# A change to a kernel

A Trainium2 kernel in raw Bass. Each change is traced through the code before it is run; then its result is given, and at the end why.

## The inputs

From the reference program:

~~~python
kernel_name = 'mk_cond_resid_d1_seqx_r4_586c96'
~~~

The reference program's inputs, by name, type and shape:

~~~text
x: float32 [128, 64, 1024]
cond_512: float32 [128, 128]
L0_cond_weights: float32 [4, 64, 64, 3]
L0_cond_biases: float32 [4, 64]
L0_cond_mod_w: float32 [4, 64, 128]
L0_cond_mod_b: float32 [4, 64]
~~~

## The kernel

This version passes the check below.

~~~python
from contextlib import ExitStack
import concourse.bass as bass
from concourse import mybir
ALU = mybir.AluOpType
ACT = mybir.ActivationFunctionType
F32 = mybir.dt.float32
F32R = mybir.dt.float32r
B = 128
C = 64
NG = 8
NGR = B // NG
Q = 4
NQ = B // Q
EC = 32
K = 513
XR = 3
TR = 2
EPS = 1e-8 * (C * 9)
STAGE_A = [[(0, 0)], [(0, 1), (1, 0)], [(1, 1)]]
STAGE_B = [[0, 1], [0, 1, 2], [0, 1, 2], [2]]
PIECE_SLOT = [0, 0, 1, 2, 3, 4, 5]
def build(nc, xin, xe, l0, a2, b1, q3, ed, wt, mwt, bb, st, out):
    with ExitStack() as ctx:
        def sb(name, shape, dt=F32):
            return ctx.enter_context(nc.sbuf_tensor(name, shape, dt))
        def sem(name):
            return ctx.enter_context(nc.semaphore(name))
        X = sb("X", [128, XR, Q, K])
        T = sb("T", [128, TR, Q, K])
        xh = sb("xh", [128, 2, K + 1], F32R)
        xl = sb("xl", [128, 2, K + 1], F32R)
        zh = sb("zh", [128, 2, 516], F32R)
        zl = sb("zl", [128, 2, 516], F32R)
        Wh = sb("Wh", [128, 2, 4, NG, 2, C], F32R)
        Wl = sb("Wl", [128, 2, 4, NG, 2, C], F32R)
        GT = sb("GT", [128, 4, NG * C])
        Q2f = sb("Q2f", [128, 3, NG * C])
        Q2h = sb("Q2h", [128, 3, NG * C], F32R)
        Q2l = sb("Q2l", [128, 3, NG * C], F32R)
        Q3f = sb("Q3f", [128, 2, NG * C])
        Q3h = sb("Q3h", [128, 2, NG * C], F32R)
        Q3l = sb("Q3l", [128, 2, NG * C], F32R)
        L0f = sb("L0f", [128, 256])
        L0h = sb("L0h", [128, 256], F32R)
        L0l = sb("L0l", [128, 256], F32R)
        A2f = sb("A2f", [128, 256])
        A2h = sb("A2h", [128, 256], F32R)
        A2l = sb("A2l", [128, 256], F32R)
        B1h = sb("B1h", [128, 6, 2, C], F32R)
        B1l = sb("B1l", [128, 6, 2, C], F32R)
        q3s = sb("q3s", [128, 2, C])
        E = sb("E", [128, 4, 3, 128])
        MW = sb("MW", [128, 4, 128])
        ST = sb("ST", [128, B])
        BB = sb("BB", [128, 2, 4])
        S = sb("S", [128, 4, B])
        AA = sb("AA", [128, 4, B])
        DD = sb("DD", [128, 4, B])
        tmp = sb("tmp", [128, 4, B])
        WSQ = sb("WSQ", [64, 4, 128])
        WSM = sb("WSM", [64, 2, 128])
        D10 = sb("D10", [128, B])
        D10c = sb("D10c", [128, B])
        D21 = sb("D21", [128, B])
        D32 = sb("D32", [128, B])
        b0z = sb("b0z", [128, B])
        hb = sb("hb", [128, B])
        cv = sb("cv", [128, B])
        XE = sb("XE", [128, B, 7])
        XS = sb("XS", [128, EC, 7])
        ZE = sb("ZE", [128, EC, 6])
        Y = sb("Y", [128, EC, 10])
        Y1 = sb("Y1", [128, EC, 9])
        Y2 = sb("Y2", [128, EC, 8])
        U = sb("U", [128, EC, 8])
        HH = sb("HH", [128, EC, 8])
        XB = sb("XB", [128, EC, 5])
        EP = sb("EP", [128, B, 2])
        WT = T[0:64, 0].rearrange("p q k -> p (q k)")[:, 0:1536].rearrange("p (l t m) -> p l t m", l=4, t=3)
        SQ = T[0:64, 1].rearrange("p q k -> p (q k)")[:, 0:1536].rearrange("p (l t m) -> p l t m", l=4, t=3)
        b1s = GT[:, 0:3, :].rearrange("p v n -> p (v n)")[:, 0:13 * C].rearrange("p (s i) -> p s i", i=C)
        b1p = Q2f[:, :, :].rearrange("p v n -> p (v n)")
        RR = GT[:, 3, :].rearrange("p (l b) -> p l b", l=4)
        b1w = GT[:, 0:3, :].rearrange("p v n -> p (v n)")
        def psum(name):
            return ctx.enter_context(nc.psum_tensor(name, [128, 512], F32))
        pz = [psum("pz0"), psum("pz1")]
        po = [psum("po0"), psum("po1")]
        pc = [psum("pc0"), psum("pc1")]
        pe_ = psum("pe")
        ps = psum("ps")
        s_in = {n: sem("i_" + n) for n in ("mwt", "st", "bb", "wt", "q3", "a2", "l0", "b1", "ed", "xe")}
        s_x = [sem(f"x{i}") for i in range(XR)]
        s_st = [sem(f"st{i}") for i in range(TR)]
        s_wx, s_wc = sem("wx"), sem("wc")
        s_xh, s_xl, s_zh, s_zl = sem("xh"), sem("xl"), sem("zh"), sem("zl")
        s_z, s_o, s_t = sem("z"), sem("o"), sem("t")
        s_fin = sem("fin")
        s_c, s_ce = sem("c"), sem("ce")
        s_q3f, s_q3h, s_q3l = sem("q3f"), sem("q3h"), sem("q3l")
        s_q2h, s_q2l, s_wh, s_wl = sem("q2h"), sem("q2l"), sem("wh"), sem("wl")
        s_e, s_ed = sem("e"), sem("ed")
        s_pp, s_ch = sem("pp"), sem("ch")
        s_ms = sem("ms")
        s_sq = sem("sq")
        s_sc, s_wh0 = sem("sc"), sem("wh0")
        s_b1 = sem("b1")
        SC_SQ2, SC_A2, SC_WL, SC_SQ, SC_A, SC_D, SC_HB1, SC_HB2, SC_CV = range(1, 10)
        r32 = lambda ap: ap.bitcast(F32)
        def bc(ap, n):
            return ap.unsqueeze(2).to_broadcast([ap.shape[0], ap.shape[1], n])
        def split_mm(eng, o, wh_, wl_, rh, rl, first, last):
            eng.matmul(o, wh_, rh, start=first, stop=False)
            eng.matmul(o, wh_, rl, start=False, stop=False)
            return eng.matmul(o, wl_, rh, start=False, stop=last)
        gslice = lambda ap, g: ap[:, g * NG:(g + 1) * NG]
        g3 = lambda ap: ap.rearrange("p (b o) -> p b o", b=NG)
        groups_edge = {}
        for k in range(4):
            groups_edge[(0, (0, 1, 3, 4)[k])] = (0, k)
        for c in range(1, B // EC):
            for k in range(4):
                groups_edge[(EC // NG * c - 1, 2 * k)] = (c, k)
        block = ctx.enter_context(nc.Block())
        @block.sync
        def _(sp):
            for n, dst, src in (("mwt", MW[:], mwt.rearrange("p (l m) -> p l m", l=4)),
                                ("bb", BB[:], bb.rearrange("p (k l) -> p k l", k=2)),
                                ("b1", b1w[:, 0:19 * C], b1),
                                ("q3", q3s[:], q3.rearrange("p (k o) -> p k o", k=2))):
                sp.dma_start(dst, src).then_inc(s_in[n], 16)
            def load(n):
                if n >= XR:
                    sp.wait_ge(s_fin, n - XR + 1)
                sp.dma_start(X[:, n % XR], xin[n * Q:(n + 1) * Q].rearrange("b p k -> p b k")
                             ).then_inc(s_x[n % XR], 16)
            def store(n):
                if n < NQ - 1:
                    sp.wait_ge(s_fin, n + 1)
                    sp.dma_start(out[n * Q:(n + 1) * Q].rearrange("b p k -> p b k"), T[:, n % TR]
                                 ).then_inc(s_st[n % TR], 16)
                    return
                for j in range(Q):
                    sp.wait_ge(s_fin, n + 1 + j)
                    sp.dma_start(out[n * Q + j], T[:, n % TR, j, :]).then_inc(s_st[n % TR], 16)
            load(0)
            sp.dma_start(XE[:], xe).then_inc(s_in["xe"], 16)
            for n in range(1, XR):
                load(n)
            for n in range(NQ):
                store(n)
                if n + XR < NQ:
                    load(n + XR)
            for i in range(TR):
                sp.wait_ge(s_st[i], 16 * (len(range(i, NQ, TR)) + (Q - 1 if (NQ - 1) % TR == i else 0)))
        @block.tensor
        def _(pe):
            def conv_z(b):
                pe.wait_ge(s_xh, b + 1)
                pe.wait_ge(s_xl, b + 1)
                if b >= 2:
                    pe.wait_ge(s_zh, b - 1)
                    pe.wait_ge(s_zl, b - 1)
                for j in range(2):
                    m = split_mm(pe, pz[b % 2][:, :], L0h[:, 128 * j:128 * j + 128], L0l[:, 128 * j:128 * j + 128],
                                 xh[:, b % 2, j:j + 512], xl[:, b % 2, j:j + 512], j == 0, j == 1)
                m.then_inc(s_z, 1)
            def conv_o(b):
                g, i = divmod(b, NG)
                if i == 0:
                    pe.wait_ge(s_wh, 4 * (g + 1))
                    pe.wait_ge(s_wl, 4 * (g + 1))
                    pe.wait_ge(s_wx, 4 * (g + 1))
                    pe.wait_ge(s_wc, 4 * (g + 1))
                pe.wait_ge(s_zh, b + 1)
                pe.wait_ge(s_zl, b + 1)
                if b >= 2:
                    pe.wait_ge(s_t, b - 1)
                for j in range(4):
                    w = [t[:, g % 2, j, i].rearrange("p r o -> p (r o)") for t in (Wh, Wl)]
                    m = split_mm(pe, po[b % 2][:, :], w[0], w[1], zh[:, b % 2, j:j + 512], zl[:, b % 2, j:j + 512],
                                 j == 0, j == 3)
                m.then_inc(s_o, 1)
            def piece(g, k):
                n = 7 * g + k
                o = pc[n % 2][:, :]
                if n >= 2:
                    pe.wait_ge(s_ce, n - 1)
                if k == 0:
                    pe.wait_ge(s_q3h, g + 1)
                    pe.wait_ge(s_q3l, g + 1)
                if k < 3:
                    prods = STAGE_A[k]
                    for x, (p, d) in enumerate(prods):
                        m = split_mm(pe, o, A2h[:, 128 * d:128 * d + 128], A2l[:, 128 * d:128 * d + 128],
                                     Q3h[:, p, :], Q3l[:, p, :], x == 0, x == len(prods) - 1)
                else:
                    v = k - 3
                    need = 3 * g + STAGE_B[v][-1] + 1
                    pe.wait_ge(s_q2h, need)
                    pe.wait_ge(s_q2l, need)
                    for x, p in enumerate(STAGE_B[v]):
                        w = [t[:, 2 * v - p + 1].rearrange("p r i -> p (r i)") for t in (B1h, B1l)]
                        m = split_mm(pe, o, w[0], w[1],
                                     Q2h[:, p, :], Q2l[:, p, :], x == 0, x == len(STAGE_B[v]) - 1)
                m.then_inc(s_c, 1)
            def edge(c, k):
                pe.wait_ge(s_ed, 5 * c + k + 1)
                if k == 0:
                    for t in range(3):
                        m = pe.matmul(pe_[:, 0:5 * EC], E[:, 0, t, :], XS[:, :, t:t + 5], start=t == 0, stop=t == 2)
                elif k == 1:
                    pe.matmul(pe_[:, 0:5 * EC], E[:, 1, 0, :], ZE[:, :, 1:6], start=True, stop=False)
                    pe.matmul(pe_[:, 0:5 * EC], E[:, 1, 2, :], ZE[:, :, 0:5], start=False, stop=True)
                    m = pe.matmul(pe_[:, 5 * EC:9 * EC], E[:, 1, 1, :], ZE[:, :, 1:5], start=True, stop=True)
                elif k == 2:
                    for t in range(3):
                        m = pe.matmul(pe_[:, 0:6 * EC], E[:, 2, t, :], U[:, :, t:t + 6], start=t == 0, stop=t == 2)
                else:
                    for t in range(3):
                        m = pe.matmul(pe_[:, 0:2 * EC], E[:, 3, t, :], XB[:, :, t:t + 3:2], start=t == 0, stop=t == 2)
                m.then_inc(s_e, 1)
            for n in ("mwt", "st"):
                pe.wait_ge(s_in[n], 16)
            for l in range(4):
                m = pe.matmul(ps[:, l * 128:l * 128 + 128], MW[:, l, :], ST[:, :], start=True, stop=True)
            m.then_inc(s_pp, 1)
            pe.wait_ge(s_sc, SC_SQ2)
            pe.matmul(ps[:, 256:384], WSQ[:, 2, :], tmp[0:64, 2, :], start=True, stop=True).then_inc(s_pp, 1)
            pe.wait_ge(s_sc, SC_SQ)
            for l in (0, 1, 3):
                m = pe.matmul(ps[:, l * 128:l * 128 + 128], WSQ[:, l, :], tmp[0:64, l, :], start=True, stop=True)
            m.then_inc(s_pp, 1)
            pe.wait_ge(s_wh0, 2)
            piece(0, 0)
            piece(0, 1)
            conv_z(0)
            piece(0, 2)
            pe.wait_ge(s_b1, 7)
            pe.wait_ge(s_wh0, 4)
            piece(0, 3)
            pe.wait_ge(s_sc, SC_HB1)
            pe.matmul(ps[:, 0:128], WSM[:, 0, :], tmp[0:64, 0, :], start=True, stop=True).then_inc(s_pp, 1)
            piece(0, 4)
            pe.wait_ge(s_sc, SC_HB2)
            pe.matmul(ps[:, 128:256], WSM[:, 1, :], tmp[0:64, 1, :], start=True, stop=True).then_inc(s_pp, 1)
            for k in range(5, 7):
                piece(0, k)
            pe.wait_ge(s_in["ed"], 16)
            for b in range(B):
                g, i = divmod(b, NG)
                if b + 1 < B:
                    conv_z(b + 1)
                conv_o(b)
                if g + 1 < NGR:
                    for k in range(7):
                        if PIECE_SLOT[k] == i:
                            piece(g + 1, k)
                if (g, i) in groups_edge:
                    edge(*groups_edge[(g, i)])
        @block.scalar
        def _(act):
            for n, dst, src in (("st", ST[:], st),
                                ("wt", WT, wt.rearrange("p (l t m) -> p l t m", l=4, t=3)),
                                ("a2", A2f[:], a2), ("l0", L0f[:], l0),
                                ("ed", E[:], ed.rearrange("p (l t m) -> p l t m", l=4, t=3))):
                act.dma_start(dst, src).then_inc(s_in[n], 16)
            def x_high(b):
                n = b // Q
                if b % Q == 0:
                    act.wait_ge(s_x[n % XR], 16 * (n // XR + 1))
                if b >= 2:
                    act.wait_ge(s_z, b - 1)
                act.activation(xh[:, b % 2, 0:K], X[:, n % XR, b % Q, :], ACT.Identity,
                               scale=S[:, 0, b:b + 1]).then_inc(s_xh, 1)
            def z_high(b):
                act.wait_ge(s_z, b + 1)
                if b >= 2:
                    act.wait_ge(s_o, b - 1)
                act.activation(zh[:, b % 2, 1:513], pz[b % 2][:, :], ACT.Identity,
                               bias=b0z[:, b:b + 1]).then_inc(s_zh, 1)
            def t_out(b):
                n = b // Q
                act.wait_ge(s_o, b + 1)
                if b % Q == 0 and n >= TR:
                    act.wait_ge(s_st[n % TR], 16 * (n // TR))
                act.activation(T[:, n % TR, b % Q, 1:K], po[b % 2][:, :], ACT.Identity,
                               bias=cv[:, b:b + 1], scale=DD[:, 3, b:b + 1]).then_inc(s_t, 1)
            def q3_high(g):
                act.wait_ge(s_q3f, g + 1)
                if g:
                    act.wait_ge(s_c, 7 * (g - 1) + 3)
                act.copy(Q3h[:, :, :], Q3f[:, :, :]).then_inc(s_q3h, 1)
            def piece(g, k):
                act.wait_ge(s_ce, 7 * g + k + 1)
                if k < 3:
                    if g:
                        act.wait_ge(s_c, 7 * g)
                    act.copy(Q2h[:, k, :], Q2f[:, k, :]).then_inc(s_q2h, 1)
                else:
                    if g >= 2 and k == 3:
                        act.wait_ge(s_o, NG * (g - 1))
                    v, w = k - 3, Wh[:, g % 2]
                    act.copy(w[:, v, :, 0, :], g3(GT[:, v, :])).then_inc(s_wh, 1)
                    if v < 3:
                        act.copy(w[0:64, v + 1, :, 1, :], g3(GT[64:128, v, :]))
                    act.copy(w[64:128, v, :, 1, :], g3(GT[0:64, v, :])).then_inc(s_wx, 1)
            act.wait_ge(s_in["l0"], 16)
            act.copy(L0h[:], L0f[:]).then_inc(s_wh0, 1)
            act.wait_ge(s_in["a2"], 16)
            act.copy(A2h[:], A2f[:]).then_inc(s_wh0, 1)
            act.wait_ge(s_sc, SC_A2)
            act.activation(RR[:, 2, :], AA[:, 2, :], ACT.Sqrt).then_inc(s_sq, 1)
            act.wait_ge(s_ms, 1)
            x_high(0)
            q3_high(0)
            act.wait_ge(s_sc, SC_A)
            act.activation(RR[:, 0:2, :], AA[:, 0:2, :], ACT.Sqrt)
            act.activation(RR[:, 3, :], AA[:, 3, :], ACT.Sqrt).then_inc(s_sq, 1)
            piece(0, 0)
            piece(0, 1)
            act.wait_ge(s_b1, 6)
            for h in range(2):
                act.copy(B1h[:, :, h, :], b1s[:, 2 * h:2 * h + 11:2, :]).then_inc(s_wh0, 1)
            piece(0, 2)
            act.wait_ge(s_sc, SC_D)
            z_high(0)
            x_high(1)
            for k in range(3, 7):
                piece(0, k)
            q3_high(1)
            act.wait_ge(s_sc, SC_CV)
            for b in range(B):
                g, i = divmod(b, NG)
                if b + 2 < B:
                    x_high(b + 2)
                if b + 1 < B:
                    z_high(b + 1)
                if g + 1 < NGR:
                    for k in range(7):
                        if PIECE_SLOT[k] == i - 1:
                            piece(g + 1, k)
                t_out(b)
                if i == 4 and g + 2 < NGR:
                    q3_high(g + 2)
        @block.gpsimd
        def _(pool):
            for t in (zh, zl):
                pool.memset(r32(t[:, :, 0:1]), 0.0)
                pool.memset(r32(t[:, :, 513:516]), 0.0)
            for d in range(2):
                pool.memset(r32(Wh[0:64, d, 0, :, 1, :]), 0.0)
                pool.memset(r32(Wl[0:64, d, 0, :, 1, :]), 0.0)
            for t in (ZE, Y, U, HH):
                last = pool.memset(t[:], 0.0)
            last.then_inc(s_ms, 1)
            pool.wait_ge(s_in["b1"], 16)
            src, dst = b1w, b1p
            for x, n in enumerate(range(18, 12, -1)):
                pool.tensor_tensor(dst[:, 0:n * C], src[:, C:(n + 1) * C], src[:, 0:n * C], ALU.add
                                   ).then_inc(s_b1, 1)
                pool.wait_ge(s_b1, x + 1)
                src, dst = dst, src
            pool.wait_ge(s_wh0, 4)
            for h in range(2):
                m = pool.tensor_tensor(B1l[:, :, h, :], b1s[:, 2 * h:2 * h + 11:2, :], r32(B1h[:, :, h, :]),
                                       ALU.subtract)
            m.then_inc(s_b1, 1)
            def q3_full(g):
                pool.wait_ge(s_q3h, g)
                pool.wait_ge(s_q3l, g)
                for p in range(2):
                    m = pool.tensor_tensor(g3(Q3f[:, p, :]), q3s[:, p, :].unsqueeze(1).to_broadcast([128, NG, C]),
                                           bc(gslice(D32, g), C), ALU.mult)
                m.then_inc(s_q3f, 1)
            def q3_low(g):
                pool.wait_ge(s_q3h, g + 1)
                pool.tensor_tensor(Q3l[:, :, :], Q3f[:, :, :], r32(Q3h[:, :, :]), ALU.subtract).then_inc(s_q3l, 1)
            def piece(g, k):
                if k < 3:
                    pool.wait_ge(s_q2h, 3 * g + k + 1)
                    pool.tensor_tensor(Q2l[:, k, :], Q2f[:, k, :], r32(Q2h[:, k, :]), ALU.subtract
                                       ).then_inc(s_q2l, 1)
                else:
                    pool.wait_ge(s_wh, 4 * g + k - 2)
                    v, d = k - 3, g % 2
                    a, h = g3(GT[:, v, :]), r32(Wh[:, d, v, :, 0, :])
                    pool.tensor_tensor(Wl[:, d, v, :, 0, :], a, h, ALU.subtract).then_inc(s_wl, 1)
            for k in range(3, 7):
                piece(0, k)
            q3_full(1)
            q3_low(1)
            pool.wait_ge(s_sc, SC_CV)
            for j in range(TR):
                pool.memset(T[0:64, j, :, 0:1], 0.0)
            for b in range(B):
                g, i = divmod(b, NG)
                if g + 1 < NGR:
                    for k in range(7):
                        if PIECE_SLOT[k] == i - 1:
                            piece(g + 1, k)
                if g + 2 < NGR:
                    if i == 3:
                        q3_full(g + 2)
                    if i == 5:
                        q3_low(g + 2)
        @block.vector
        def _(dve):
            chain = [0]
            def link(ins):
                chain[0] += 1
                ins.then_inc(s_ch, 1)
                dve.wait_ge(s_ch, chain[0])
            def reached(ins):
                ins.then_inc(s_sc, 1)
            tt = dve.tensor_tensor
            bias = lambda l: BB[:, 0, l:l + 1]
            def x_low(b):
                dve.wait_ge(s_xh, b + 1)
                if b >= 2:
                    dve.wait_ge(s_z, b - 1)
                dve.scalar_tensor_tensor(out=xl[:, b % 2, 0:K], in0=X[:, b // Q % XR, b % Q, :],
                                         scalar=S[:, 0, b:b + 1], in1=r32(xh[:, b % 2, 0:K]),
                                         op0=ALU.mult, op1=ALU.subtract).then_inc(s_xl, 1)
            def z_low(b):
                dve.wait_ge(s_zh, b + 1)
                if b >= 2:
                    dve.wait_ge(s_o, b - 1)
                dve.scalar_tensor_tensor(out=zl[:, b % 2, 1:513], in0=pz[b % 2][:, :],
                                         scalar=b0z[:, b:b + 1], in1=r32(zh[:, b % 2, 1:513]),
                                         op0=ALU.add, op1=ALU.subtract).then_inc(s_zl, 1)
            def piece(g, k):
                n = 7 * g + k
                dve.wait_ge(s_c, n + 1)
                src = g3(pc[n % 2][:, :])
                if k < 3:
                    if g:
                        dve.wait_ge(s_q2h, 3 * (g - 1) + k + 1)
                        dve.wait_ge(s_q2l, 3 * (g - 1) + k + 1)
                    tt(g3(Q2f[:, k, :]), src, bc(gslice(D21, g), C), ALU.mult).then_inc(s_ce, 1)
                else:
                    if g:
                        dve.wait_ge(s_wx, 4 * (g - 1) + k - 2)
                        dve.wait_ge(s_wl, 4 * (g - 1) + k - 2)
                    tt(g3(GT[:, k - 3, :]), src, bc(gslice(D10c, g), C), ALU.mult).then_inc(s_ce, 1)
            def cross(g, v):
                w = Wl[:, g % 2]
                dve.wait_ge(s_wl, 4 * g + v + 1)
                if v < 3:
                    dve.tensor_copy(w[0:64, v + 1, :, 1, :], r32(w[64:128, v, :, 0, :]))
                dve.tensor_copy(w[64:128, v, :, 1, :], r32(w[0:64, v, :, 0, :])).then_inc(s_wc, 1)
            def finish(n):
                dve.wait_ge(s_t, Q * (n + 1))
                dve.wait_ge(s_ed, 5 * (n * Q // EC) + 5)
                e = EP[:, n * Q:(n + 1) * Q, :]
                dve.tensor_copy(T[64:128, n % TR, :, 0:512:511], e[64:128])
                link(dve.tensor_copy(T[0:64, n % TR, :, 1:513:511], e[0:64]))
                tt(T[:, n % TR], T[:, n % TR], X[:, n % XR], ALU.add).then_inc(s_fin, 1)
            def finish_last(j):
                n = NQ - 1
                b = n * Q + j
                t = T[:, n % TR, j, :]
                dve.wait_ge(s_t, b + 1)
                dve.wait_ge(s_ed, 5 * (b // EC) + 5)
                dve.tensor_copy(t[64:128, 0:512:511], EP[64:128, b, :])
                link(dve.tensor_copy(t[0:64, 1:513:511], EP[0:64, b, :]))
                tt(t, t, X[:, n % XR, j, :], ALU.add).then_inc(s_fin, 1)
            def edge_in(c):
                cs = slice(c * EC, (c + 1) * EC)
                tt(XS[:], XE[:, cs, :], bc(S[:, 0, cs], 7), ALU.mult).then_inc(s_ed, 1)
            def edge(c, k):
                cs = slice(c * EC, (c + 1) * EC)
                dve.wait_ge(s_e, 4 * c + k + 1)
                lo, hi = slice(0, 64), slice(64, 128)
                if k == 0:
                    v = Y1[:, :, 0:5]
                    link(tt(v, pe_[:, 0:5 * EC].rearrange("p (b n) -> p b n", n=5), bc(b0z[:, cs], 5), ALU.add))
                    tt(ZE[lo, :, 1:6], v[lo], bc(D10[lo, cs], 5), ALU.mult)
                    tt(ZE[hi, :, 0:5], v[hi], bc(D10[hi, cs], 5), ALU.mult).then_inc(s_ed, 1)
                elif k == 1:
                    v = Y1[:, :, :]
                    tt(v[:, :, 0:5], pe_[:, 0:5 * EC].rearrange("p (b n) -> p b n", n=5),
                       bc(S[:, 1, cs], 5), ALU.mult)
                    link(tt(v[:, :, 5:9], pe_[:, 5 * EC:9 * EC].rearrange("p (b n) -> p b n", n=4),
                            bc(S[:, 1, cs], 4), ALU.mult))
                    for h, o in ((lo, 1), (hi, 0)):
                        dve.tensor_scalar(Y[h, :, o:o + 9:2], v[h, :, 0:5], BB[h, 0, 1:2], None, ALU.add)
                        m = dve.tensor_scalar(Y[h, :, o + 1:o + 8:2], v[h, :, 5:9], BB[h, 0, 1:2], None, ALU.add)
                    link(m)
                    link(tt(Y1[:, :, 0:9], Y[:, :, 1:10], Y[:, :, 0:9], ALU.add))
                    link(tt(Y2[:, :, 0:8], Y1[:, :, 1:9], Y1[:, :, 0:8], ALU.add))
                    link(tt(Y1[:, :, 0:7], Y2[:, :, 1:8], Y2[:, :, 0:7], ALU.add))
                    for h, o in ((lo, 1), (hi, 0)):
                        m = dve.scalar_tensor_tensor(out=U[h, :, o:o + 7], in0=Y1[h, :, 0:7], scalar=0.25,
                                                     in1=bc(S[h, 2, cs], 7), op0=ALU.mult, op1=ALU.mult)
                    m.then_inc(s_ed, 1)
                elif k == 2:
                    v = Y1[:, :, 0:6]
                    link(tt(v, pe_[:, 0:6 * EC].rearrange("p (b n) -> p b n", n=6), bc(DD[:, 2, cs], 6), ALU.mult))
                    for h, o in ((lo, 2), (hi, 0)):
                        m = dve.tensor_scalar(HH[h, :, o:o + 6], v[h], BB[h, 0, 2:3], None, ALU.add)
                    link(m)
                    link(tt(Y1[:, :, 0:7], HH[:, :, 1:8], HH[:, :, 0:7], ALU.add))
                    link(tt(Y2[:, :, 0:6], Y1[:, :, 1:7], Y1[:, :, 0:6], ALU.add))
                    link(tt(Y1[:, :, 0:5], Y2[:, :, 1:6], Y2[:, :, 0:5], ALU.add))
                    dve.scalar_tensor_tensor(out=XB[:], in0=Y1[:, :, 0:5], scalar=0.125, in1=bc(S[:, 3, cs], 5),
                                             op0=ALU.mult, op1=ALU.mult).then_inc(s_ed, 1)
                else:
                    v = Y1[:, :, 0:2]
                    link(tt(v, pe_[:, 0:2 * EC].rearrange("p (b n) -> p b n", n=2), bc(DD[:, 3, cs], 2), ALU.mult))
                    for h, n in ((lo, 0), (hi, 1)):
                        dve.tensor_scalar(EP[hi, cs, n:n + 1], v[h, :, 0:1], BB[h, 0, 3:4], None, ALU.add)
                        m = dve.tensor_scalar(EP[lo, cs, n:n + 1], v[h, :, 1:2], BB[h, 0, 3:4], None, ALU.add)
                    m.then_inc(s_ed, 1)
            def newton(l):
                link(tt(tmp[:, l], RR[:, l], RR[:, l], ALU.mult))
                link(tt(tmp[:, l], tmp[:, l], AA[:, l], ALU.mult))
                link(dve.tensor_scalar(tmp[:, l], tmp[:, l], -0.5, 1.5, ALU.mult, ALU.add))
                link(tt(DD[:, l], tmp[:, l], RR[:, l], ALU.mult))
            psv = ps[:, :].rearrange("p (l b) -> p l b", l=4)
            dve.wait_ge(s_in["wt"], 16)
            link(tt(SQ[:, 2], WT[:, 2], WT[:, 2], ALU.mult))
            link(tt(WSQ[:, 2, :], SQ[:, 2, 0], SQ[:, 2, 1], ALU.add))
            tt(WSQ[:, 2, :], WSQ[:, 2, :], SQ[:, 2, 2], ALU.add)
            dve.wait_ge(s_in["bb"], 16)
            dve.wait_ge(s_pp, 1)
            link(tt(S[:], psv, bc(BB[:, 1, :], B), ALU.add))
            reached(tt(tmp[:, 2], S[:, 2], S[:, 2], ALU.mult))
            tt(SQ[:, 0:2], WT[:, 0:2], WT[:, 0:2], ALU.mult)
            dve.wait_ge(s_pp, 2)
            reached(dve.tensor_scalar(AA[:, 2], psv[:, 2], EPS, None, ALU.add))
            dve.wait_ge(s_wh0, 2)
            tt(L0l[:], L0f[:], r32(L0h[:]), ALU.subtract)
            reached(tt(A2l[:], A2f[:], r32(A2h[:]), ALU.subtract))
            dve.wait_ge(s_sq, 1)
            link(dve.reciprocal(RR[:, 2], RR[:, 2]))
            newton(2)
            link(tt(D32[:], DD[:, 2], S[:, 3], ALU.mult))
            dve.wait_ge(s_in["q3"], 16)
            for p in range(2):
                m = tt(g3(Q3f[:, p, :]), q3s[:, p, :].unsqueeze(1).to_broadcast([128, NG, C]),
                       bc(gslice(D32, 0), C), ALU.mult)
            m.then_inc(s_q3f, 1)
            link(tt(SQ[:, 3], WT[:, 3], WT[:, 3], ALU.mult))
            tt(WSQ[:, 0:2], SQ[:, 0:2, 0], SQ[:, 0:2, 1], ALU.add)
            link(tt(WSQ[:, 3], SQ[:, 3, 0], SQ[:, 3, 1], ALU.add))
            dve.wait_ge(s_q3h, 1)
            tt(Q3l[:, :, :], Q3f[:, :, :], r32(Q3h[:, :, :]), ALU.subtract).then_inc(s_q3l, 1)
            tt(WSQ[:, 0:2], WSQ[:, 0:2], SQ[:, 0:2, 2], ALU.add)
            tt(WSQ[:, 3], WSQ[:, 3], SQ[:, 3, 2], ALU.add)
            tt(tmp[:, 0:2], S[:, 0:2], S[:, 0:2], ALU.mult)
            tt(D21[:], S[:, 1], S[:, 2], ALU.mult)
            reached(tt(tmp[:, 3], S[:, 3], S[:, 3], ALU.mult))
            x_low(0)
            dve.wait_ge(s_pp, 3)
            dve.tensor_scalar(AA[:, 0:2], psv[:, 0:2], EPS, None, ALU.add)
            reached(dve.tensor_scalar(AA[:, 3], psv[:, 3], EPS, None, ALU.add))
            def q2_low(k):
                dve.wait_ge(s_q2h, k + 1)
                tt(Q2l[:, k, :], Q2f[:, k, :], r32(Q2h[:, k, :]), ALU.subtract).then_inc(s_q2l, 1)
            dve.wait_ge(s_b1, 6)
            piece(0, 0)
            dve.wait_ge(s_sq, 2)
            dve.reciprocal(RR[:, 0:2], RR[:, 0:2])
            q2_low(0)
            piece(0, 1)
            link(dve.reciprocal(RR[:, 3], RR[:, 3]))
            q2_low(1)
            piece(0, 2)
            link(tt(tmp[:], RR, RR, ALU.mult))
            q2_low(2)
            link(tt(tmp[:], tmp[:], AA[:], ALU.mult))
            link(dve.tensor_scalar(tmp[:], tmp[:], -0.5, 1.5, ALU.mult, ALU.add))
            tt(DD[:, 0:2], tmp[:, 0:2], RR[:, 0:2], ALU.mult)
            link(tt(DD[:, 3], tmp[:, 3], RR[:, 3], ALU.mult))
            link(dve.scalar_tensor_tensor(out=D10c[:], in0=DD[:, 0], scalar=1.0 / 32.0, in1=DD[:, 1],
                                          op0=ALU.mult, op1=ALU.mult))
            link(tt(b0z[:], AA[:, 0], DD[:, 0], ALU.mult))
            reached(dve.tensor_scalar(b0z[:], b0z[:], bias(0), None, ALU.mult))
            link(tt(WSM[:], WT[:, 2:4, 0], WT[:, 2:4, 1], ALU.add))
            tt(WSM[:], WSM[:], WT[:, 2:4, 2], ALU.add)
            reached(dve.tensor_scalar(tmp[:, 0, :], S[:, 2, :], bias(1), 2.0, ALU.mult, ALU.mult))
            dve.wait_ge(s_ms, 1)
            z_low(0)
            x_low(1)
            piece(0, 3)
            dve.wait_ge(s_pp, 4)
            link(tt(hb[:], ps[:, 0:128], DD[:, 2, :], ALU.mult))
            link(dve.tensor_scalar(hb[:], hb[:], bias(2), None, ALU.add))
            reached(tt(tmp[:, 1, :], hb[:], S[:, 3, :], ALU.mult))
            piece(0, 4)
            cross(0, 0)
            piece(0, 5)
            cross(0, 1)
            dve.wait_ge(s_pp, 5)
            link(tt(cv[:], ps[:, 128:256], DD[:, 3, :], ALU.mult))
            reached(dve.tensor_scalar(cv[:], cv[:], bias(3), None, ALU.add))
            piece(0, 6)
            cross(0, 2)
            cross(0, 3)
            tt(D10[:], DD[:, 0], DD[:, 1], ALU.mult)
            dve.wait_ge(s_in["xe"], 16)
            edge_in(0)
            for b in range(B + 1):
                g, i = divmod(b, NG)
                if b + 2 < B:
                    x_low(b + 2)
                if b + 1 < B:
                    z_low(b + 1)
                if g + 1 < NGR:
                    for k in range(7):
                        if PIECE_SLOT[k] == i - 1:
                            piece(g + 1, k)
                    for k in range(3, 7):
                        if PIECE_SLOT[k] == i - 2:
                            cross(g + 1, k - 3)
                pg, pi = divmod(b - 1, NG)
                if (pg, pi) in groups_edge:
                    c, k = groups_edge[(pg, pi)]
                    edge(c, k)
                    if k == 3 and c + 1 < B // EC:
                        edge_in(c + 1)
                if b == 6:
                    finish(0)
                elif b > 6 and b % Q == 0 and b < B:
                    finish(b // Q - 1)
                if b > B - Q:
                    finish_last(b - 1 - (B - Q))
def layouts(x, cond_512, w, bia, mw, mb):
    import numpy as np
    f = np.float32
    B, C, L = x.shape
    xp = np.zeros((B, C, L + 2), f); xp[:, :, 1:L + 1] = x
    xin = np.ascontiguousarray(xp.reshape(B, C, L // 2 + 1, 2).transpose(0, 3, 1, 2)).reshape(B, 128, L // 2 + 1)
    xe = np.concatenate([xp[:, :, 0:7], xp[:, :, L - 5:L + 2]], axis=1).transpose(1, 0, 2)
    l0 = np.zeros((2, C, 2, 2, C), f)
    for j in range(2):
        for r in range(2):
            for h in range(2):
                t = 2 * j + r - h
                if 0 <= t < 3: l0[r, :, j, h, :] = w[0, :, :, t].T
    a2 = np.zeros((2, C, 4, C), f)
    for s in range(4):
        for r in range(2):
            if 0 <= s - r < 3: a2[r, :, s, :] = w[2, :, :, s - r]
    b1 = np.zeros((2, C, 19, C), f)
    for s in range(-8, 11):
        for r in range(2):
            if 0 <= s - r < 3: b1[r, :, s + 8, :] = w[1, :, :, 2 - (s - r)].T
    q3 = np.zeros((2, C, 2, C), f)
    for p in range(2):
        for r in range(2):
            if 2 * p + r < 3: q3[r, :, p, :] = w[3, :, :, 2 * p + r].T
    ed = np.zeros((2, C, 4, 3, 2, C), f)
    for s in range(2):
        ed[s, :, :, :, s, :] = w.transpose(2, 0, 3, 1)
        ed[s, :, 1, :, s, :] = w[1].transpose(0, 2, 1)
    wt = w.transpose(2, 0, 3, 1)
    wt = np.stack([wt, wt], axis=3)
    mwt = np.stack([mw.transpose(2, 0, 1)] * 2, axis=2)
    bb = np.stack([bia.T, mb.T], axis=1)
    bb = np.concatenate([bb, bb], axis=0)
    out = dict(xin=xin, xe=xe, l0=l0.reshape(128, 256), a2=a2.reshape(128, 256), b1=b1.reshape(128, 19 * 64),
               q3=q3.reshape(128, 128), ed=ed.reshape(128, 12 * 128), wt=wt.reshape(64, 12 * 128),
               mwt=mwt.reshape(128, 512), bb=bb.reshape(128, 8), st=cond_512.T)
    return {k: np.ascontiguousarray(v) for k, v in out.items()}
_ORDER = ["xin", "xe", "l0", "a2", "b1", "q3", "ed", "wt", "mwt", "bb", "st"]
def kernel(x, cond_512, L0_cond_weights, L0_cond_biases, L0_cond_mod_w, L0_cond_mod_b):
    import numpy as np
    import concourse.bacc as bacc
    from concourse.bass_utils import run_bass_kernel_spmd
    d = layouts(*(np.asarray(a) for a in (x, cond_512, L0_cond_weights, L0_cond_biases, L0_cond_mod_w,
                                          L0_cond_mod_b)))
    d["xe"] = d["xe"].reshape(128, B, 7)
    nc = bacc.Bacc("TRN2", target_bir_lowering=False, num_devices=1)
    arrays = {f"in_{n}": d[n] for n in _ORDER}
    args = [nc.dram_tensor(f"in_{n}", d[n].shape, F32, kind="ExternalInput").ap() for n in _ORDER]
    out = nc.dram_tensor("out_0", (B, 128, K), F32, kind="ExternalOutput").ap()
    build(nc, *args, out)
    r = run_bass_kernel_spmd(nc, [arrays], core_ids=[0])
    o = r.results[0]["out_0"].reshape(B, 2, C, K).transpose(0, 2, 3, 1).reshape(B, C, 2 * K)
    return np.ascontiguousarray(o[:, :, 1:2 * K - 1])
~~~

## The check

Each version is built for the chip and then run in the instruction-level simulator with its race detector on. The run must end, and the outputs must be finite and agree with the reference within bounds. A version can fail by a data race, a semaphore race, a deadlock, NaN or inf, wrong values, a read of memory that it has not written, or a refusal by the build. The simulator fills memory that was never written with NaN and refuses most reads of bytes that still belong to an earlier tile.

## Change 1, to the kernel above

~~~diff
--- before.py
+++ after.py
@@ -105,7 +105,7 @@
         s_sq = sem("sq")
         s_sc, s_wh0 = sem("sc"), sem("wh0")
         s_b1 = sem("b1")
-        SC_SQ2, SC_A2, SC_WL, SC_SQ, SC_A, SC_D, SC_HB1, SC_HB2, SC_CV = range(1, 10)
+        SC_SQ2, SC_A2, SC_SQ, SC_WL, SC_A, SC_D, SC_HB1, SC_HB2, SC_CV = range(1, 10)
         r32 = lambda ap: ap.bitcast(F32)
         def bc(ap, n):
             return ap.unsqueeze(2).to_broadcast([ap.shape[0], ap.shape[1], n])
@@ -126,7 +126,7 @@
         def _(sp):
             for n, dst, src in (("mwt", MW[:], mwt.rearrange("p (l m) -> p l m", l=4)),
                                 ("bb", BB[:], bb.rearrange("p (k l) -> p k l", k=2)),
-                                ("b1", b1w[:, 0:19 * C], b1),
+                                ("b1", b1w[:, 0:13 * C], b1),
                                 ("q3", q3s[:], q3.rearrange("p (k o) -> p k o", k=2))):
                 sp.dma_start(dst, src).then_inc(s_in[n], 16)
             def load(n):
@@ -231,21 +231,18 @@
             for l in (0, 1, 3):
                 m = pe.matmul(ps[:, l * 128:l * 128 + 128], WSQ[:, l, :], tmp[0:64, l, :], start=True, stop=True)
             m.then_inc(s_pp, 1)
-            pe.wait_ge(s_wh0, 2)
+            pe.wait_ge(s_sc, SC_WL)
             piece(0, 0)
             piece(0, 1)
             conv_z(0)
             piece(0, 2)
             pe.wait_ge(s_b1, 7)
-            pe.wait_ge(s_wh0, 4)
-            piece(0, 3)
+            for k in range(3, 7):
+                piece(0, k)
             pe.wait_ge(s_sc, SC_HB1)
             pe.matmul(ps[:, 0:128], WSM[:, 0, :], tmp[0:64, 0, :], start=True, stop=True).then_inc(s_pp, 1)
-            piece(0, 4)
             pe.wait_ge(s_sc, SC_HB2)
             pe.matmul(ps[:, 128:256], WSM[:, 1, :], tmp[0:64, 1, :], start=True, stop=True).then_inc(s_pp, 1)
-            for k in range(5, 7):
-                piece(0, k)
             pe.wait_ge(s_in["ed"], 16)
             for b in range(B):
                 g, i = divmod(b, NG)
@@ -305,6 +302,9 @@
                     if v < 3:
                         act.copy(w[0:64, v + 1, :, 1, :], g3(GT[64:128, v, :]))
                     act.copy(w[64:128, v, :, 1, :], g3(GT[0:64, v, :])).then_inc(s_wx, 1)
+            act.wait_ge(s_in["wt"], 16)
+            act.activation(SQ[:, 0:2], WT[:, 0:2], ACT.Square)
+            act.activation(SQ[:, 3], WT[:, 3], ACT.Square).then_inc(s_sq, 1)
             act.wait_ge(s_in["l0"], 16)
             act.copy(L0h[:], L0f[:]).then_inc(s_wh0, 1)
             act.wait_ge(s_in["a2"], 16)
@@ -313,15 +313,15 @@
             act.activation(RR[:, 2, :], AA[:, 2, :], ACT.Sqrt).then_inc(s_sq, 1)
             act.wait_ge(s_ms, 1)
             x_high(0)
+            act.wait_ge(s_b1, 6)
+            for h in range(2):
+                act.copy(B1h[:, :, h, :], b1s[:, 2 * h:2 * h + 11:2, :]).then_inc(s_wh0, 1)
             q3_high(0)
             act.wait_ge(s_sc, SC_A)
             act.activation(RR[:, 0:2, :], AA[:, 0:2, :], ACT.Sqrt)
             act.activation(RR[:, 3, :], AA[:, 3, :], ACT.Sqrt).then_inc(s_sq, 1)
             piece(0, 0)
             piece(0, 1)
-            act.wait_ge(s_b1, 6)
-            for h in range(2):
-                act.copy(B1h[:, :, h, :], b1s[:, 2 * h:2 * h + 11:2, :]).then_inc(s_wh0, 1)
             piece(0, 2)
             act.wait_ge(s_sc, SC_D)
             z_high(0)
@@ -351,15 +351,17 @@
             for d in range(2):
                 pool.memset(r32(Wh[0:64, d, 0, :, 1, :]), 0.0)
                 pool.memset(r32(Wl[0:64, d, 0, :, 1, :]), 0.0)
+            pool.memset(b1p[:, 0:13 * C], 0.0)
             for t in (ZE, Y, U, HH):
                 last = pool.memset(t[:], 0.0)
             last.then_inc(s_ms, 1)
+            pool.wait_ge(s_ms, 1)
             pool.wait_ge(s_in["b1"], 16)
             src, dst = b1w, b1p
-            for x, n in enumerate(range(18, 12, -1)):
-                pool.tensor_tensor(dst[:, 0:n * C], src[:, C:(n + 1) * C], src[:, 0:n * C], ALU.add
-                                   ).then_inc(s_b1, 1)
-                pool.wait_ge(s_b1, x + 1)
+            for n in range(1, 7):
+                a, e = 2 * C, (6 + n) * C
+                pool.tensor_tensor(dst[:, a:e], src[:, a:e], src[:, a - C:e - C], ALU.add).then_inc(s_b1, 1)
+                pool.wait_ge(s_b1, n)
                 src, dst = dst, src
             pool.wait_ge(s_wh0, 4)
             for h in range(2):
@@ -386,7 +388,7 @@
                     v, d = k - 3, g % 2
                     a, h = g3(GT[:, v, :]), r32(Wh[:, d, v, :, 0, :])
                     pool.tensor_tensor(Wl[:, d, v, :, 0, :], a, h, ALU.subtract).then_inc(s_wl, 1)
-            for k in range(3, 7):
+            for k in range(7):
                 piece(0, k)
             q3_full(1)
             q3_low(1)
@@ -526,78 +528,71 @@
             dve.wait_ge(s_pp, 1)
             link(tt(S[:], psv, bc(BB[:, 1, :], B), ALU.add))
             reached(tt(tmp[:, 2], S[:, 2], S[:, 2], ALU.mult))
-            tt(SQ[:, 0:2], WT[:, 0:2], WT[:, 0:2], ALU.mult)
+            tt(tmp[:, 0:2], S[:, 0:2], S[:, 0:2], ALU.mult)
+            tt(tmp[:, 3], S[:, 3], S[:, 3], ALU.mult)
             dve.wait_ge(s_pp, 2)
             reached(dve.tensor_scalar(AA[:, 2], psv[:, 2], EPS, None, ALU.add))
-            dve.wait_ge(s_wh0, 2)
-            tt(L0l[:], L0f[:], r32(L0h[:]), ALU.subtract)
-            reached(tt(A2l[:], A2f[:], r32(A2h[:]), ALU.subtract))
             dve.wait_ge(s_sq, 1)
+            tt(WSQ[:, 0:2], SQ[:, 0:2, 0], SQ[:, 0:2, 1], ALU.add)
+            link(tt(WSQ[:, 3], SQ[:, 3, 0], SQ[:, 3, 1], ALU.add))
+            tt(WSQ[:, 0:2], WSQ[:, 0:2], SQ[:, 0:2, 2], ALU.add)
+            reached(tt(WSQ[:, 3], WSQ[:, 3], SQ[:, 3, 2], ALU.add))
+            dve.wait_ge(s_sq, 2)
             link(dve.reciprocal(RR[:, 2], RR[:, 2]))
-            newton(2)
+            newton(slice(2, 3))
             link(tt(D32[:], DD[:, 2], S[:, 3], ALU.mult))
             dve.wait_ge(s_in["q3"], 16)
             for p in range(2):
                 m = tt(g3(Q3f[:, p, :]), q3s[:, p, :].unsqueeze(1).to_broadcast([128, NG, C]),
                        bc(gslice(D32, 0), C), ALU.mult)
             m.then_inc(s_q3f, 1)
-            link(tt(SQ[:, 3], WT[:, 3], WT[:, 3], ALU.mult))
-            tt(WSQ[:, 0:2], SQ[:, 0:2, 0], SQ[:, 0:2, 1], ALU.add)
-            link(tt(WSQ[:, 3], SQ[:, 3, 0], SQ[:, 3, 1], ALU.add))
-            dve.wait_ge(s_q3h, 1)
-            tt(Q3l[:, :, :], Q3f[:, :, :], r32(Q3h[:, :, :]), ALU.subtract).then_inc(s_q3l, 1)
-            tt(WSQ[:, 0:2], WSQ[:, 0:2], SQ[:, 0:2, 2], ALU.add)
-            tt(WSQ[:, 3], WSQ[:, 3], SQ[:, 3, 2], ALU.add)
-            tt(tmp[:, 0:2], S[:, 0:2], S[:, 0:2], ALU.mult)
-            tt(D21[:], S[:, 1], S[:, 2], ALU.mult)
-            reached(tt(tmp[:, 3], S[:, 3], S[:, 3], ALU.mult))
-            x_low(0)
+            dve.wait_ge(s_wh0, 2)
+            tt(L0l[:], L0f[:], r32(L0h[:]), ALU.subtract)
+            reached(tt(A2l[:], A2f[:], r32(A2h[:]), ALU.subtract))
             dve.wait_ge(s_pp, 3)
             dve.tensor_scalar(AA[:, 0:2], psv[:, 0:2], EPS, None, ALU.add)
             reached(dve.tensor_scalar(AA[:, 3], psv[:, 3], EPS, None, ALU.add))
-            def q2_low(k):
-                dve.wait_ge(s_q2h, k + 1)
-                tt(Q2l[:, k, :], Q2f[:, k, :], r32(Q2h[:, k, :]), ALU.subtract).then_inc(s_q2l, 1)
+            dve.wait_ge(s_q3h, 1)
+            tt(Q3l[:, :, :], Q3f[:, :, :], r32(Q3h[:, :, :]), ALU.subtract).then_inc(s_q3l, 1)
+            tt(D21[:], S[:, 1], S[:, 2], ALU.mult)
+            x_low(0)
+            dve.wait_ge(s_sq, 3)
+            link(dve.reciprocal(RR[:, 0:2], RR[:, 0:2]))
             dve.wait_ge(s_b1, 6)
             piece(0, 0)
-            dve.wait_ge(s_sq, 2)
-            dve.reciprocal(RR[:, 0:2], RR[:, 0:2])
-            q2_low(0)
+            link(tt(tmp[:, 0:2], RR[:, 0:2], RR[:, 0:2], ALU.mult))
+            link(tt(tmp[:, 0:2], tmp[:, 0:2], AA[:, 0:2], ALU.mult))
             piece(0, 1)
-            link(dve.reciprocal(RR[:, 3], RR[:, 3]))
-            q2_low(1)
-            piece(0, 2)
-            link(tt(tmp[:], RR, RR, ALU.mult))
-            q2_low(2)
-            link(tt(tmp[:], tmp[:], AA[:], ALU.mult))
-            link(dve.tensor_scalar(tmp[:], tmp[:], -0.5, 1.5, ALU.mult, ALU.add))
-            tt(DD[:, 0:2], tmp[:, 0:2], RR[:, 0:2], ALU.mult)
-            link(tt(DD[:, 3], tmp[:, 3], RR[:, 3], ALU.mult))
+            link(dve.tensor_scalar(tmp[:, 0:2], tmp[:, 0:2], -0.5, 1.5, ALU.mult, ALU.add))
+            link(tt(DD[:, 0:2], tmp[:, 0:2], RR[:, 0:2], ALU.mult))
             link(dve.scalar_tensor_tensor(out=D10c[:], in0=DD[:, 0], scalar=1.0 / 32.0, in1=DD[:, 1],
                                           op0=ALU.mult, op1=ALU.mult))
+            piece(0, 2)
             link(tt(b0z[:], AA[:, 0], DD[:, 0], ALU.mult))
             reached(dve.tensor_scalar(b0z[:], b0z[:], bias(0), None, ALU.mult))
+            dve.wait_ge(s_ms, 1)
+            z_low(0)
             link(tt(WSM[:], WT[:, 2:4, 0], WT[:, 2:4, 1], ALU.add))
             tt(WSM[:], WSM[:], WT[:, 2:4, 2], ALU.add)
             reached(dve.tensor_scalar(tmp[:, 0, :], S[:, 2, :], bias(1), 2.0, ALU.mult, ALU.mult))
-            dve.wait_ge(s_ms, 1)
-            z_low(0)
             x_low(1)
             piece(0, 3)
+            piece(0, 4)
+            cross(0, 0)
+            piece(0, 5)
+            cross(0, 1)
+            piece(0, 6)
+            cross(0, 2)
             dve.wait_ge(s_pp, 4)
             link(tt(hb[:], ps[:, 0:128], DD[:, 2, :], ALU.mult))
             link(dve.tensor_scalar(hb[:], hb[:], bias(2), None, ALU.add))
             reached(tt(tmp[:, 1, :], hb[:], S[:, 3, :], ALU.mult))
-            piece(0, 4)
-            cross(0, 0)
-            piece(0, 5)
-            cross(0, 1)
+            cross(0, 3)
+            link(dve.reciprocal(RR[:, 3], RR[:, 3]))
+            newton(slice(3, 4))
             dve.wait_ge(s_pp, 5)
             link(tt(cv[:], ps[:, 128:256], DD[:, 3, :], ALU.mult))
             reached(dve.tensor_scalar(cv[:], cv[:], bias(3), None, ALU.add))
-            piece(0, 6)
-            cross(0, 2)
-            cross(0, 3)
             tt(D10[:], DD[:, 0], DD[:, 1], ALU.mult)
             dve.wait_ge(s_in["xe"], 16)
             edge_in(0)
@@ -643,10 +638,10 @@
     for s in range(4):
         for r in range(2):
             if 0 <= s - r < 3: a2[r, :, s, :] = w[2, :, :, s - r]
-    b1 = np.zeros((2, C, 19, C), f)
-    for s in range(-8, 11):
+    b1 = np.zeros((2, C, 13, C), f)
+    for s in range(-2, 11):
         for r in range(2):
-            if 0 <= s - r < 3: b1[r, :, s + 8, :] = w[1, :, :, 2 - (s - r)].T
+            if 0 <= s - r < 3: b1[r, :, s + 2, :] = w[1, :, :, 2 - (s - r)].T
     q3 = np.zeros((2, C, 2, C), f)
     for p in range(2):
         for r in range(2):
@@ -660,7 +655,7 @@
     mwt = np.stack([mw.transpose(2, 0, 1)] * 2, axis=2)
     bb = np.stack([bia.T, mb.T], axis=1)
     bb = np.concatenate([bb, bb], axis=0)
-    out = dict(xin=xin, xe=xe, l0=l0.reshape(128, 256), a2=a2.reshape(128, 256), b1=b1.reshape(128, 19 * 64),
+    out = dict(xin=xin, xe=xe, l0=l0.reshape(128, 256), a2=a2.reshape(128, 256), b1=b1.reshape(128, 13 * 64),
                q3=q3.reshape(128, 128), ed=ed.reshape(128, 12 * 128), wt=wt.reshape(64, 12 * 128),
                mwt=mwt.reshape(128, 512), bb=bb.reshape(128, 8), st=cond_512.T)
     return {k: np.ascontiguousarray(v) for k, v in out.items()}
~~~

### Trace

1. The diff in order.
 - Semaphore constants: `SC_SQ` and `SC_WL` swap, to 3 and 4.
 - SP: the b1 DMA shrinks from 19*C to 13*C columns of `b1w` (GT[:,0:3]).
 - PE: `piece(0,0)` waits on `SC_WL`. Pieces 3 to 6 run together, before the two matmuls into `ps`. The `s_wh0` waits go.
 - ACT: two Square activations into SQ (T slot 1) with a new `s_sq` increment. The B1h copies move ahead of `q3_high(0)`.
 - Pool: memset of `b1p` (Q2f), a wait on `s_ms`, and six blur passes over slots from 2 upward. `piece(0,k)` runs for all seven k.
 - DVE: the SQ/WSQ/tmp work is reordered and `q2_low` goes. `reciprocal(RR[:, 3])` and `newton(slice(3, 4))` move behind `piece(0, 6)` and `cross(0, 3)`.
 - Layouts: b1 has 13 slots, with s from -2 to 10.

2. Does the `s_sc` numbering fit? DVE calls `reached` for tmp[:,2] (1), AA[:,2] (2), WSQ[:,3] (3 = SC_SQ), A2l (4 = SC_WL), AA[:,3] (5), b0z (6), tmp[:,0] (7), tmp[:,1] (8) and cv (9). That matches the new tuple. PE at SC_WL has L0l and A2l complete, and DVE waited `s_wh0` 2 before them, so L0h and A2h are covered.

3. Squares. ACT waits `s_in["wt"]` 16, writes SQ[:,0:2] and SQ[:,3], and raises `s_sq` to 1. DVE waits 1 before the WSQ sums, 2 before `RR[:, 2]`, and 3 before `RR[:, 0:2]`. ACT raises it exactly three times, in that order. The link after WSQ[:,3] also separates the first sums from the second ones. SQ[:,2] is DVE's own. This closes.

4. tmp reuse. PE reads tmp[0:64, l] for l=0,1,3 before `s_pp` reaches 3. Meanwhile `newton(slice(2,3))` writes only tmp[:,2], after `s_pp` 2. DVE's writes of tmp[:,0:2] follow `dve.wait_ge(s_pp, 3)`. tmp[:,0] is rewritten for HB1 after the linked DD[:,0:2]. This closes.

5. Blur passes. `src[:, a:e]` with a=2C: n=1 covers slots 2..6, n=3 covers 2..8, n=6 covers 2..11. Nonzero taps load at slots 2..5 (s from 0 to 3) and grow by one each pass, reaching slot 11. Slot 1 is zero in b1w by DMA and in b1p by the memset, which `pool.wait_ge(s_ms, 1)` orders across the Q7 cores. Each pass is followed by its `s_b1` wait. After six swaps the result lies in b1w, which `b1s` views. Slot 12 is never written by a pass and keeps its DMA zero. The values are as before.

6. Removed `s_wh0` 4 on PE. Pool waits `s_wh0` 4 before the B1l subtracts that bring `s_b1` to 7, and PE waits `s_b1` 7. B1h is therefore ordered too. DVE's `piece(0,3)` overwrites b1s in GT only after PE's piece, hence after all B1h and B1l reads. Q2f is overwritten by `piece(0,0)` after `s_b1` 6, when the last b1p read is complete.

7. Is there a deadlock at startup?
 - ACT reaches the B1h copies after `x_high(0)`, and Pool gets `s_wh0` 4.
 - DVE's SC_A needs `s_pp` 3, which needs SC_SQ, already reached.
 - `q3_high(0)` then feeds Q3l, and PE runs pieces 0 and 1. DVE evacuates both, ACT raises `s_q2h` and Pool raises `s_q2l`.
 - `z_low(0)` follows SC_D, so ACT's `z_high(0)` can run.
 - `cross(0,v)` needs Pool's `s_wl` v+1, supplied after ACT's copy. DVE reaches `s_pp` 4 after PE finishes pieces 3..6, which DVE has evacuated.
 No cycle.

8. Where does RR live? `RR = GT[:, 3, :].rearrange("p (l b) -> p l b", l=4)`, so RR[:,3] is columns 384..511 of GT[:,3,:]. The DVE `piece(0, 6)` has k-3=3 and writes `g3(GT[:, k - 3, :])`, all 512 columns. RR[:,0:2] was consumed into linked DD[:,0:2] before that. RR[:,3] was not: `link(dve.reciprocal(RR[:, 3], RR[:, 3]))` now comes after. The square root from ACT is lost, and the reciprocal reads folded weights.

9. Does anything order that in-place reciprocal against readers of GT[:,3]? ACT `piece(0,6)` issues `act.copy(w[:, v, :, 0, :], g3(GT[:, v, :])).then_inc(s_wh, 1)` (s_wh=4). Next it issues `act.copy(w[64:128, v, :, 1, :], g3(GT[0:64, v, :])).then_inc(s_wx, 1)` (s_wx=4). Pool waits `s_wh` 4, reads GT[:,3] and raises `s_wl` to 4. DVE's `cross(0,3)` waits `s_wl` 4, so the Pool read and the first ACT copy are ordered. The second ACT copy signals only `s_wx`. DVE's waits between are `s_wl` 3, `s_pp` 4, `s_wl` 4 and its own chain. PE's increment to `s_pp` 4 does not depend on `s_wx`, which PE first waits on in `conv_o(0)`. The read of GT[0:64,3,384:512] and DVE's write of the same bytes have no ordering path. That is a data race, whatever the usual timing.

10. What values does the reciprocal produce? `piece(0,6)` uses B1 index 2*3-2+1=5, whose h=1 half is slot 2+10=12, the zero slot of step 5. B1h and B1l there are zero, so pc rows 64..127 and GT[64:128,3] are zero. This agrees with ACT never copying GT[64:128,3] for v=3. The reciprocal then yields inf on the upper half, and wrong finite numbers at best below. `newton(slice(3,4))` carries these into DD[:,3], cv and every output.

11. Remaining places. D21 is written before `piece(0,0)`, with links between. D10c is linked before piece 3. The `ps` reads before the HB1 and HB2 matmuls are ordered by SC_A and SC_HB2. The SQ/WT space in T is reused only after SC_CV. Nothing else fails.

12. Forecast: the moved reciprocal of RR[:,3] is fatal. Its write over GT[0:64,3] is unordered with ACT's `s_wx` copy on every schedule. The same instruction also creates inf from zeros, which could be reported instead. The race attaches to the access itself, before the corrupted DD[:,3] is consumed, so a data race ranks first, with inf/NaN second and wrong values third.

Verdict before the run: it fails with a data race (chance of passing: 2 in 100).

### Result

The version failed with a data race.

~~~text
RaceCondition: Single-core race (core 0)
WRITE(GT) without proper synchronization with prior op READ(GT) which is Activation instruction #32, but this WRITE is only synchronized with Activation instructions through #31.
Prior Instruction I-4478 : ACT TensorCopy out=[dt.float32r@Wh_set+527424:[[8192, 64], [128, 8], [1, 64]]] in=[dt.float32@GT_set+1536:[[2048, 64], [1, 512]]]  update:S[wx]++1
Current Instruction I-6304 : DVE Reciprocal out=[dt.float32@GT_set+1920:[[2048, 128], [1, 128]]] in=[dt.float32@GT_set+1920:[[2048, 128], [1, 128]]]  update:S[ch]++1
~~~

## Trying a fix

Step 9 found this race: I-4478, Activation instruction #32, reads GT from offset 1536 and raises wx, while the Reciprocal I-6304 writes from 1920 = 1536 + 384, ordered only through #31. With `RR` kept in `GT[:, 3]`, step 8's loss of RR[:, 3] requires the reciprocal and Newton step before `piece(0, 6)`; a wait on `s_wx` alone would leave wrong data.

~~~diff
--- before.py
+++ after.py
@@ -582,4 +582,6 @@
             piece(0, 5)
             cross(0, 1)
+            link(dve.reciprocal(RR[:, 3], RR[:, 3]))
+            newton(slice(3, 4))
             piece(0, 6)
             cross(0, 2)
@@ -589,6 +591,4 @@
             reached(tt(tmp[:, 1, :], hb[:], S[:, 3, :], ALU.mult))
             cross(0, 3)
-            link(dve.reciprocal(RR[:, 3], RR[:, 3]))
-            newton(slice(3, 4))
             dve.wait_ge(s_pp, 5)
             link(tt(cv[:], ps[:, 128:256], DD[:, 3, :], ALU.mult))
~~~

The linked reciprocal and all Newton reads of RR[:, 3] now finish before `piece(0, 6)` overwrites GT[:, 3]. ACT reads those weights only after `s_ce` reaches 7, so the race and the lost square root both go. `s_sq` 3 and `s_pp` 3 already cover RR, AA and tmp[:, 3]. The moved lines wait only on DVE's own chain, so no cycle appears. The remaining risk is a fault in the reordered startup that this race hid. Chance of passing: 92 in 100.

The patched version passed the check.

The patch cures the fault: the reciprocal and Newton step finish on the square root before `piece(0, 6)` overwrites their row. The pass also answers the forecast's worry about a second, hidden fault under this check, though the patched version was not run on a chip. It gives up only the placement behind `cross(0, 3)`; the work still runs later than in the first kernel. Separate storage for `RR` would also serve.

## Why change 1 failed

A write must be ordered after every earlier read of its bytes by another engine, as the message shows for this pair; an increment from another compute instruction of the reader covers only the reads up to that one. In the first kernel every use of `RR` ended in the linked `DD[:, 3]` before `piece(0, 3)`, so no weight had yet been written over the view and ACT had nothing there to read.

A chip would be harmed: by the code, the reciprocal reads folded weights instead of the square root, so `DD[:, 3]`, the scale in `t_out`, is wrong even if the race never bites (not run).

The trace in hindsight. The forecast was right. Step 9 decided it, and step 8 supplied the alias.

Step 4 has one false statement: "DVE's writes of tmp[:,0:2] follow `dve.wait_ge(s_pp, 3)`". The first one, `tt(tmp[:, 0:2], S[:, 0:2], S[:, 0:2], ALU.mult)`, stands before the wait for `s_pp` 2; only the later overwrites follow 3. The closure survives, since PE reads after `SC_SQ`.

Step 10 has a false statement too: "ACT never copying GT[64:128,3] for v=3". The first copy, `act.copy(w[:, v, :, 0, :], g3(GT[:, v, :]))`, reads all 128 partitions; only the cross copy out of `GT[64:128, v, :]` is skipped for v=3. The zeros follow from slot 12 alone, so step 10's inf from the zero upper half is sound by the code but not run. In the patched version the reciprocal no longer meets those zeros.

The result settles the doubt in step 12 over which would be reported first. The pass of the patched version, which keeps the other edits, supports the closures of steps 2 to 7.

To carry over. When a read or in-place update of a scratch view is moved later, expand the view to its backing buffer and find that buffer's next writer and every reader. Where no drain or barrier stands between, check that the new write waits, directly or through another engine, for each compute reader on another engine, on an increment from that reader or from a later compute instruction of that reader's engine, since two copies of one row may raise different semaphores.
